# Moving the V projection of the next batch into the following turn, and re-spacing the statistics, split and finish slots in the pipelined attention and FFN kernel

A Trainium2 kernel in raw Bass, reviewed for correctness before it was run.

## The reference

~~~python
import numpy as np
import jax
import jax.numpy as jnp
def _softmax(x, axis=-1):
    return jax.nn.softmax(x, axis=axis)
def _gelu(x):
    return jax.nn.gelu(x, approximate=True)
def _silu(x):
    return jax.nn.silu(x)
def _sigmoid(x):
    return jax.nn.sigmoid(x)
def _layernorm(x, axis=-1, eps=1e-05):
    m = jnp.mean(x, axis=axis, keepdims=True)
    v = jnp.var(x, axis=axis, keepdims=True)
    return (x - m) / jnp.sqrt(v + eps)
def _scatter_add(tgt, idx, src, axis=0):
    return tgt.at[idx].add(src)
def _segment_sum(src, seg, n):
    return jax.ops.segment_sum(src, seg, n)
kernel_name = 'mk_sandwich_d1_jaxref_r8_0c12e7'
def setup_inputs(seed: int=0):
    np.random.seed(seed)
    _w = jnp.asarray
    def _L0_attn_setup():
        import jax, jax.numpy as jnp
        import numpy as np
        B, S, D, H = (2, 256, 128, 16)
        HD = D // H
        LN_EPS = 1e-05
        key = jax.random.key(seed)
        ks = jax.random.split(key, 8)
        inv = 1.0 / np.sqrt(D)
        return {'embedded': jax.random.normal(ks[0], (B, S, D), dtype=jnp.float32), 'Wq': jax.random.normal(ks[1], (D, D), dtype=jnp.float32) * inv, 'bq': jax.random.normal(ks[2], (D,), dtype=jnp.float32) * 0.01, 'Wk': jax.random.normal(ks[3], (D, D), dtype=jnp.float32) * inv, 'bk': jax.random.normal(ks[4], (D,), dtype=jnp.float32) * 0.01, 'Wv': jax.random.normal(ks[5], (D, D), dtype=jnp.float32) * inv, 'bv': jax.random.normal(ks[6], (D,), dtype=jnp.float32) * 0.01, 'gamma': jnp.ones((D,), dtype=jnp.float32), 'beta': jnp.zeros((D,), dtype=jnp.float32)}
    _L0_attn_in = _L0_attn_setup()
    def _L0_ffn_setup():
        import jax, jax.numpy as jnp
        import numpy as np
        EPS = 1e-08
        def _ternary_linear(x, w):
            alpha = jnp.mean(jnp.abs(w))
            w_t = jnp.sign(w) * (jnp.abs(w) > 0.5 * alpha).astype(w.dtype)
            w_q = w + jax.lax.stop_gradient(w_t - w)
            d = x.shape[-1]
            rms = jnp.sqrt(jnp.sum(x * x, axis=-1, keepdims=True)) / jnp.sqrt(jnp.asarray(d, x.dtype))
            x_norm = x / (rms + EPS)
            return jnp.einsum('bsd,fd->bsf', x_norm, w_q)
        key = jax.random.key(seed)
        k1, k2, k3 = jax.random.split(key, 3)
        d_model, d_ff = (128, 512)
        B, S = (4, 512)
        x = jax.random.normal(k1, (B, S, d_model), dtype=jnp.float32)
        w_up = jax.random.normal(k2, (d_ff, d_model), dtype=jnp.float32) * 0.02
        w_down = jax.random.normal(k3, (d_model, d_ff), dtype=jnp.float32) * 0.02
        return {'x': x, 'w_up': w_up, 'w_down': w_down}
    _L0_ffn_in = _L0_ffn_setup()
    _d = {'L0_attn_embedded': _L0_attn_in['embedded'], 'L0_attn_Wq': _L0_attn_in['Wq'], 'L0_attn_bq': _L0_attn_in['bq'], 'L0_attn_Wk': _L0_attn_in['Wk'], 'L0_attn_bk': _L0_attn_in['bk'], 'L0_attn_Wv': _L0_attn_in['Wv'], 'L0_attn_bv': _L0_attn_in['bv'], 'L0_attn_gamma': _L0_attn_in['gamma'], 'L0_attn_beta': _L0_attn_in['beta'], 'L0_ffn_w_up': _L0_ffn_in['w_up'], 'L0_ffn_w_down': _L0_ffn_in['w_down']}
    _x0 = _d['L0_attn_embedded']
    _d['L0_attn_embedded'] = jax.random.normal(jax.random.fold_in(jax.random.key(seed), 1), (16, 512, 128), dtype=_x0.dtype)
    del _x0
    return _d
def reference(L0_attn_embedded, L0_attn_Wq, L0_attn_bq, L0_attn_Wk, L0_attn_bk, L0_attn_Wv, L0_attn_bv, L0_attn_gamma, L0_attn_beta, L0_ffn_w_up, L0_ffn_w_down):
    def _L0_attn_ref(embedded, Wq, bq, Wk, bk, Wv, bv, gamma, beta):
        import jax, jax.numpy as jnp
        import numpy as np
        B, S, D, H = (2, 256, 128, 16)
        HD = D // H
        LN_EPS = 1e-05
        b, s, d = embedded.shape
        q = embedded @ Wq.T + bq
        k = embedded @ Wk.T + bk
        v = embedded @ Wv.T + bv
        q = q.reshape(b, s, H, HD).transpose(0, 2, 1, 3)
        k = k.reshape(b, s, H, HD).transpose(0, 2, 1, 3)
        v = v.reshape(b, s, H, HD).transpose(0, 2, 1, 3)
        qk = jnp.einsum('bhqd,bhkd->bhqk', q, k)
        qk = jnp.where(jnp.isnan(qk), -jnp.inf, qk)
        qk = qk / jnp.float32(np.sqrt(s))
        p = jax.nn.softmax(qk, axis=-1)
        p = jnp.where(jnp.isnan(p), 0.0, p)
        v = jnp.where(jnp.isnan(v), 0.0, v)
        mask = jnp.triu(jnp.ones((s, s), dtype=p.dtype), k=0)
        p = p * mask
        z = jnp.einsum('bhqk,bhkd->bhqd', p, v)
        z = z.reshape(b, s, d)
        x = embedded + z
        mu = jnp.mean(x, axis=-1, keepdims=True)
        var = jnp.mean(jnp.square(x - mu), axis=-1, keepdims=True)
        out = (x - mu) * jax.lax.rsqrt(var + LN_EPS) * gamma + beta
        return out
    def _L0_ffn_ref(x, w_up, w_down):
        import jax, jax.numpy as jnp
        import numpy as np
        EPS = 1e-08
        def _ternary_linear(x, w):
            alpha = jnp.mean(jnp.abs(w))
            w_t = jnp.sign(w) * (jnp.abs(w) > 0.5 * alpha).astype(w.dtype)
            w_q = w + jax.lax.stop_gradient(w_t - w)
            d = x.shape[-1]
            rms = jnp.sqrt(jnp.sum(x * x, axis=-1, keepdims=True)) / jnp.sqrt(jnp.asarray(d, x.dtype))
            x_norm = x / (rms + EPS)
            return jnp.einsum('bsd,fd->bsf', x_norm, w_q)
        h = jax.nn.gelu(_ternary_linear(x, w_up), approximate=False)
        return _ternary_linear(h, w_down)
    x = L0_attn_embedded
    x = x + _layernorm(_L0_attn_ref(_layernorm(x, axis=-1), L0_attn_Wq, L0_attn_bq, L0_attn_Wk, L0_attn_bk, L0_attn_Wv, L0_attn_bv, L0_attn_gamma, L0_attn_beta), axis=-1)
    x = x + _layernorm(_L0_ffn_ref(_layernorm(x, axis=-1), L0_ffn_w_up, L0_ffn_w_down), axis=-1)
    return x
_drawn_inputs = setup_inputs
def setup_inputs(seed=0):
    import zlib
    import numpy as np
    out = dict(_drawn_inputs(seed))
    spreads = {'L0_attn_gamma': (1.0, 0.2), 'L0_attn_beta': (0.0, 0.1)}
    factors = {'L0_attn_Wq': 8.0,
     'L0_attn_bq': 33.687,
     'L0_attn_Wk': 8.0,
     'L0_attn_bk': 64.0,
     'L0_attn_Wv': 3.872,
     'L0_attn_bv': 36.002}
    for name, (base, spread) in spreads.items():
        noise = np.random.default_rng([zlib.crc32(name.encode()), seed]).standard_normal(out[name].shape)
        drawn = base * np.exp(spread * noise) if base else spread * noise
        out[name] = jnp.asarray(drawn.astype(out[name].dtype))
    for name, factor in factors.items():
        out[name] = (out[name] * factor).astype(out[name].dtype)
    return out
~~~

## The kernel before

This version passed the check below.

Parts that the change does not touch are left out, as marked.

~~~python
from contextlib import ExitStack
import numpy as np
import concourse.bass as bass
from concourse import mybir
F32 = mybir.dt.float32
BF16 = mybir.dt.bfloat16
ALU = mybir.AluOpType
ACT = mybir.ActivationFunctionType
AX_X = mybir.AxisListType.X
P = 128
B, S, D = 16, 512, 128
H, HD = 16, 8
FF = 512
T = S // P
FT = FF // P
PAIRS = H // 2
QUADS = H // 4
UNITS = PAIRS * T
STEPS = QUADS * T
LEAD = 24
LAG = 4
RING = 8
Q_PART = (0, 0, 1, 1, 0, 2)
K_PART = (0, 1, 0, 1, 2, 0)
ROWS = len(Q_PART) * HD
ROWS_ALL = 2 * ROWS
ROWS_M = ROWS_ALL + 4
INV_SQRT_S = float(1.0 / np.float32(np.sqrt(S)))
LN_EPS = 1e-5
XN_BOUND = 12.0
RMS_EPS = 1e-8
DMA = 16
class Turn:
    def __init__(self, offset, reg=None):
        self.offset, self.reg = offset, reg
    def plus(self, n):
        return Turn(self.offset + n, self.reg)
    @property
# ... lines 39 to 53 left out
def build(nc, x, wq, bq, wk, bk, wv, bv, gamma, beta, w_up, w_down, out):
    with ExitStack() as ctx:
        def sb(name, shape, dt=F32):
            return ctx.enter_context(nc.sbuf_tensor(name, shape, dt))
        def sem(name):
            return ctx.enter_context(nc.semaphore(name))
        scoresT = [ctx.enter_context(nc.psum_tensor(f"scoresT{n}", [P, 2, S], F32)) for n in range(2)]
        scores = [ctx.enter_context(nc.psum_tensor(f"scores{n}", [P, S], F32)) for n in range(2)]
        sums = ctx.enter_context(nc.psum_tensor("sums", [P, S], F32))
        misc = ctx.enter_context(nc.psum_tensor("misc", [P, S], F32))
        sums_q = sums[:, :].rearrange("p (r a) -> p a r", a=S // 32)
        misc_t = misc[:, :].rearrange("p (t c) -> p t c", t=T)
        xn_dram = nc.dram_tensor("xn_dram", [B, S, D], F32).ap()
        part_dram = nc.dram_tensor("part_dram", [2, H, ROWS, S], BF16).ap()
        shift_dram = nc.dram_tensor("shift_dram", [2, 2, H // 2, S], BF16).ap()
# ... lines 69 to 171 left out
        def _(sp):
            sp.dma_start(x_in[:, :, :], x[0].rearrange("(t p) d -> p t d", p=P)).then_inc(sm["x_loaded"], DMA)
            for n, w in enumerate((wq, wk, wv)):
                sp.dma_start(w_nat[:, n, :], w).then_inc(sm["weights_in"], DMA)
# ... lines 176 to 203 left out
            def body(i):
# ... lines 205 to 232 left out
                if has(i, "prepare"):
                    wait(sp, sm["parts_stored"], prep, 12 * DMA, 12 * DMA, setup)
                    wait(sp, sm["scoresT_ready"], i, UNITS, UNITS, setup)
                    if prep.reg is None and prep.offset < 2:
                        sp.wait_ge(sm["k_zeroed"], prep.offset + 1)
                    for which, rows in ((0, q_rows), (1, k_rows)):
                        for hp in range(2):
# ... lines 240 to 249 left out
        def _(pe):
            reads = []
            def take_misc(reader):
                if reads:
                    wait(pe, *reads[-1])
                reads.append(reader)
            pe.wait_ge(sm["weights_in"], 8 * DMA)
            pe.wait_ge(sm["ident_made"], 2)
            for n in range(3):
                last = nc.tensor.transpose(misc[:, n * P:(n + 1) * P], w_nat[:, n, :], ident[:, :])
            last.then_inc(sm["w_transposed"], 1)
            pe.wait_ge(sm["w_copied"], 1)
            def setup_ff():
                pe.wait_ge(sm["ones_made"], 1)
                pe.wait_ge(sm["abs_done"], 1)
                nc.tensor.matmul(sums[:, 0:2], ones[:, :], ff_abs[:, 0, :], start=True, stop=True
                                 ).then_inc(sm["abs_summed"], 1)
                pe.wait_ge(sm["ternary_done"], 2)
                for n in range(2):
                    for t in range(FT):
# ... lines 270 to 272 left out
            def score_unit(b, s):
                pair, kt = 2 * (s // 8) + s % 2, (s // 2) % T
                if s == 0 and b.reg is None and b.offset == 0:
                    pe.wait_ge(sm["ffT_copied"], 1)
                    pe.wait_ge(sm["one_rows_in"], DMA * 2 * PAIRS)
                if s % 16 == 0:
                    wait(pe, sm["shift_loaded"], b, 4 * DMA, 2 * DMA * (s // 16 + 1))
                wait(pe, sm["exp_done"], b, UNITS, s - 1)
                for hp in range(2):
                    h = 2 * pair + hp
# ... lines 283 to 285 left out
            def max_unit(b, u, hp):
                pair, qt = u // T, u % T
                if u == 0 and hp == 0:
                    wait(pe, sm["rows_loaded"], b, 4 * DMA, 4 * DMA)
                wait(pe, sm["max_done"], b, 2 * UNITS, 2 * u - 1 + hp)
                nc.tensor.matmul(scores[hp][:, :], q_rows[b.buf][0:ROWS_ALL, pair, qt * P:(qt + 1) * P],
                                 k_rows[b.buf][0:ROWS_ALL, 2 * pair + hp, :], start=True, stop=True
                                 ).then_inc(sm["scores_ready"], 1)
            def sum_step(b, w, half):
                quad, kt = w // T, w % T
                i, g = quad % 2, quad // 2
                n = (2 * w) % RING
                first, final = i == 0 and kt == 0, i == 1 and kt == T - 1
                if half == 0:
                    if w == 0:
                        wait(pe, sm["v_placed"], b, 2, 2)
                    if first:
                        wait(pe, sm["sums_copied"], b, 2, g)
                    wait(pe, sm["masked"], b, UNITS, 2 * w + 2)
                    for j in range(4):
                        nc.tensor.matmul(sums[32 * j:32 * j + 32, kt * P:], one_only[b.buf][:, kt, i, :],
                                         probs[n + j // 2][:, j % 2, kt * P:], start=first, stop=False)
                if half == (kt < T - 1):
                    for j in range(4):
                        last = nc.tensor.matmul(sums[32 * j:32 * j + 32, kt * P:(kt + 1) * P],
                                                v_only[b.buf][:, kt, i, 4 * g + j, :], diag[n + j // 2][:, j % 2, :],
                                                start=False, stop=False)
                if half == 1:
                    if kt:
                        for j in range(4):
                            last = nc.tensor.matmul(sums[32 * j:32 * j + 32, 0:kt * P], v_one[b.buf][:, kt, i, 4 * g + j, :],
                                                    probs[n + j // 2][:, j % 2, 0:kt * P], start=False, stop=final)
                    last.then_inc(sm["summed"], 1)
            def transpose4(src, ready):
                for t in range(T):
                    last = nc.tensor.transpose(misc_t[:, t, :], src(t), ident[:, :])
                last.then_inc(sm[ready], 1)
            def shift_transpose(b, g):
                take_misc((sm["shift_copied"], b, 2, g + 1))
                wait(pe, sm["shift_lo"], b, 2, g + 1, setup)
                nc.tensor.transpose(misc[0:64, 0:64].bitcast(BF16), shift[g][:, :, :, :].rearrange(
                    "p c h t -> p (c h t)"), ident16[:, :]).then_inc(sm["shift_ready"], 1)
            def body(i):
                post, fin, prep = i.plus(-1), i.plus(-2), i.plus(2)
                reads.clear()
                if has(i.plus(-1), "prepare"):
                    reads.append((sm["v_added"], i.plus(1), 1, 1))
                elif has(i.plus(-1), "post"):
                    reads.append((sm["up_copied"], i.plus(-2), FT, FT))
                elif has(i.plus(-1), "ahead"):
                    reads.append((sm["shift_copied"], i, 2, 1))
                for s in range(UNITS):
                    if units_of_max(i, s):
                        max_unit(*units_of_max(i, s), 0)
                    if step_of(i, s):
                        sum_step(*step_of(i, s))
                    if units_of_max(i, s):
                        max_unit(*units_of_max(i, s), 1)
                    if has(i, "finish"):
                        if 2 <= s < 2 + T:
                            t = s - 2
                            if t == 0:
                                take_misc((sm["t_copied"], fin, 1, 1))
                                wait(pe, sm["gelu_done"], fin, 1, 1)
                            for f in range(FT):
                                last = nc.tensor.matmul(misc_t[:, t, :], hT[:, f, t * P:(t + 1) * P],
                                                        downT[:, f, :], start=f == 0, stop=f == FT - 1)
                            if t == T - 1:
                                last.then_inc(sm["t_ready"], 1)
                        if s == 7:
                            take_misc((sm["ssqf_copied"], fin, 1, 1))
                            wait(pe, sm["h2_done"], fin, FT, FT)
                            for f in range(FT):
                                last = nc.tensor.matmul(misc[32 * f:32 * f + 32, :], ones[:, 0:32], h2[:, f, :],
                                                        start=True, stop=True)
                            last.then_inc(sm["ssqf_ready"], 1)
                        if s == 8:
                            take_misc((sm["ssq_copied"], fin, 1, 1))
                            wait(pe, sm["ssqf_copied"], fin, 1, 1)
                            for t in range(T):
                                last = nc.tensor.matmul(misc[:, t:t + 1], ssqf[:, t * P:(t + 1) * P], ones[:, 0:1],
                                                        start=True, stop=True)
                            last.then_inc(sm["ssq_ready"], 1)
                    if s == 9 and has(i, "attend"):
                        shift_transpose(i, 1)
                    if s == 25 and has(i, "ahead"):
                        shift_transpose(i.plus(1), 0)
                    if has(i, "post"):
                        if s == 26:
                            take_misc((sm["xrT_copied"], post, 1, 1))
                            wait(pe, sm["xr_done"], post, 1, 1)
                            transpose4(lambda t: xr[:, t, :], "xrT_ready")
                        if 27 <= s < 27 + FT:
                            f = s - 27
                            take_misc((sm["up_copied"], post, FT, f + 1))
                            if f == 0:
                                wait(pe, sm["xrT_copied"], post, 1, 1)
                            nc.tensor.matmul(misc[:, :], upT[:, f * P:(f + 1) * P], xrT[:, :],
                                             start=True, stop=True).then_inc(sm["up_ready"], 1)
                    if has(i, "prepare"):
                        if s == 10:
                            take_misc((sm["xnT_copied"], prep, 1, 1))
                            wait(pe, sm["xs_done"], prep, 1, 1)
                            transpose4(lambda t: xs[:, t, :], "xnT_ready")
                        if s == 13:
                            take_misc((sm["q_copied"], prep, 1, 1))
                            wait(pe, sm["xnT_copied"], prep, 1, 1)
                            nc.tensor.matmul(misc[:, :], wT[:, 0, :], xnT[:, :], start=True, stop=True
                                             ).then_inc(sm["q_ready"], 1)
                        if s == 15:
                            take_misc((sm["k_copied"], prep, 1, 1))
                            nc.tensor.matmul(misc[:, :], wT[:, 1, :], xnT[:, :], start=True, stop=True
                                             ).then_inc(sm["k_ready"], 1)
                        if s == 31:
                            take_misc((sm["v_added"], prep, 1, 1))
                            for t in range(T):
                                last = nc.tensor.matmul(misc_t[:, t, :], xnT[:, t * P:(t + 1) * P], wT[:, 2, :],
                                                        start=True, stop=True)
                            last.then_inc(sm["v_ready"], 1)
                            if prep.reg is None and prep.offset == 0:
                                setup_ff()
                    if has(i, "attend"):
                        score_unit(i, s)
            turns(pe, body)
        @block.scalar
        def _(act):
            act.wait_ge(sm["w_transposed"], 1)
            nc.scalar.copy(wT[:, 0:2, :], misc[:, 0:2 * P].rearrange("p (n d) -> p n d", n=2))
            nc.scalar.copy(wT[:, 2, :].rearrange("p (i g c) -> p g i c", i=2, g=2),
                           misc[:, 2 * P:3 * P].rearrange("p (g i c) -> p g i c", i=2, g=2)
                           ).then_inc(sm["w_copied"], 1)
            act.wait_ge(sm["weights_in"], 8 * DMA)
            nc.scalar.copy(bv_v[:, :].rearrange("p (i g c) -> p g i c", i=2, g=2),
                           bv_b[:, :].rearrange("p (g i c) -> p g i c", i=2, g=2)).then_inc(sm["bv_done"], 1)
            def setup_ff():
                act.wait_ge(sm["ffT_done"], 1)
                nc.scalar.copy(upT[:, :], scoresT[0][:, 0, :])
# ... lines 423 to 429 left out
            def body(i):
                post, fin, prep, ahead = i.plus(-1), i.plus(-2), i.plus(2), i.plus(1)
                for s in range(UNITS):
                    if s == 19 and has(i, "attend"):
                        wait(act, sm["summed"], i, STEPS, STEPS // 2)
                        wait(act, sm["sumsT_done"], i, 2, 0)
                        nc.scalar.copy(sums_sb[0][:, :, :], sums_q).then_inc(sm["sums_copied"], 1)
                    if has(i, "finish"):
                        if s == 6:
                            wait(act, sm["t_ready"], fin, 1, 1)
                            wait(act, sm["o_done"], fin, 1, 0)
                            nc.scalar.copy(t_sb[:, :, :], misc_t).then_inc(sm["t_copied"], 1)
                        if s == 7:
                            wait(act, sm["ssqf_ready"], fin, 1, 1)
                            wait(act, sm["ssq_ready"], fin, 1, 0)
                            nc.scalar.copy(ssqf[:, :], misc[:, :]).then_inc(sm["ssqf_copied"], 1)
                        if s == 21:
                            wait(act, sm["rsd"], fin, 1, 1)
                            normalise(t_sb, t_sb, rs_d[:, 5, :], rs_d[:, 7, :], "normd")
                    if has(i, "post"):
                        if s == 3:
                            wait(act, sm["summed"], post, STEPS, STEPS)
                            wait(act, sm["sumsT_done"], post, 2, 0)
                            nc.scalar.copy(sums_sb[1][:, :, :], sums_q).then_inc(sm["sums_copied"], 1)
                        if s == 11:
                            wait(act, sm["rsa"], post, 1, 1)
                            wait(act, sm["y_done"], post, 1, 0)
                            normalise(a_out, x1, rs["a"][:, 1, :], rs["a"][:, 3, :], "norma")
                        if s == 17:
# ... lines 459 to 473 left out
                        if s == 31:
# ... lines 475 to 477 left out
                            nc.scalar.activation(hT[:, :, :], up_sb[:, :, :], ACT.Gelu
                                                 ).then_inc(sm["gelu_done"], 1)
                    if has(i, "ahead") and s in (14, 16):
                        i2 = (s - 14) // 2
                        c = 16 * i2
                        wait(act, sm["v_done"], ahead, 1, 1)
                        nc.scalar.copy(v_one[ahead.buf][:, :, i2, :, c:c + HD],
                                       v_only[ahead.buf][:, :, i2, :, c:c + HD])
                        nc.scalar.copy(v_one[ahead.buf][:, :, i2, :, c + HD:c + 2 * HD],
                                       valid[:, :].unsqueeze(2).unsqueeze(3).broadcast_to([P, T, 8, HD]))
                        nc.scalar.copy(one_only[ahead.buf][:, :, i2, c + HD:c + 2 * HD],
                                       valid[:, :].unsqueeze(2).broadcast_to([P, T, HD])).then_inc(sm["v_placed"], 1)
                    if has(i, "prepare"):
                        if s == 7:
# ... lines 492 to 495 left out
                        if s == 10:
                            wait(act, sm["xnT_ready"], prep, 1, 1)
                            wait(act, sm["v_ready"], prep, 1, 0)
                            nc.scalar.copy(xnT[:, :], misc[:, :]).then_inc(sm["xnT_copied"], 1)
                        for at, which, n in ((13, "q", 0), (15, "k", 1)):
                            if s == at:
# ... lines 502 to 523 left out
        def _(dve):
            for n in range(2):
                nc.vector.memset(k_rows[n][0:ROWS_ALL, :, :].bitcast(F32), 0.0).then_inc(sm["k_zeroed"], 1)
            def setup_ff():
                dve.wait_ge(sm["ff_in"], 2 * DMA)
                for n in range(2):
# ... lines 530 to 539 left out
                for n in range(2):
# ... lines 541 to 553 left out
                    dve.wait_ge(sm["ternary_done"], n + 1)
            def statistics(b, src, st, mv_, st_sem, mv_sem, half):
                if half == 0:
                    for t in range(T):
# ... lines 558 to 564 left out
            def quotient(b, g, half):
# ... lines 566 to 571 left out
                wait(dve, sm["sumsT_done"], b, 2, g + 1)
                nc.vector.reciprocal(inv_den[:, :, :], sums_t[g][:, :, :, HD]).then_inc(sm["inv_done"], 1)
                wait(dve, sm["x1_done"], b, 1, 0)
                wait(dve, sm["inv_done"], b, 2, g + 1)
# ... lines 576 to 580 left out
            def split_shift(b, g):
                wait(dve, sm["max_done"], b, 2 * UNITS, UNITS * (g + 1))
                wait(dve, sm["shift_ready"], b, 2, g - 1)
                nc.vector.tensor_copy(shift[g][:, 0], neg_max[:, 8 * g:8 * g + 8, :]).then_inc(sm["shift_hi"], 1)
                wait(dve, sm["shift_hi"], b, 2, g + 1)
                nc.vector.tensor_tensor(shift[g][:, 1], neg_max[:, 8 * g:8 * g + 8, :], shift[g][:, 0],
                                        ALU.subtract).then_inc(sm["shift_lo"], 1)
                wait(dve, sm["shift_lo"], b, 2, g + 1)
            def body(i):
                post, fin, prep, ahead = i.plus(-1), i.plus(-2), i.plus(2), i.plus(1)
                for s in range(UNITS):
                    if units_of_max(i, s):
                        b, u = units_of_max(i, s)
                        for hp in range(2):
                            wait(dve, sm["scores_ready"], b, 2 * UNITS, 2 * u + hp + 1)
                            nc.vector.tensor_reduce(neg_max[:, 2 * (u // T) + hp, u % T:u % T + 1], scores[hp][:, :],
                                                    AX_X, ALU.max, negate=True).then_inc(sm["max_done"], 1)
                        if u % (UNITS // 2) == UNITS // 2 - 1:
                            split_shift(b, u // (UNITS // 2))
                    if has(i, "finish"):
                        if s == 8:
                            wait(dve, sm["ssq_ready"], fin, 1, 1)
                            wait(dve, sm["msq_done"], fin, 1, 0)
                            nc.vector.tensor_copy(ssq[:, :], misc[:, 0:T]).then_inc(sm["ssq_copied"], 1)
                        if s == 11:
                            wait(dve, sm["t_copied"], fin, 1, 1)
                        if s in (11, 12):
                            wait(dve, sm["rsd"], fin, 1, 0)
                            statistics(fin, t_sb, stat["d"], mv["d"], "statd", "mvd", s - 11)
                    if has(i, "attend") and s in (24, 26):
                        quotient(i, 0, (s - 24) // 2)
                    if has(i, "post"):
                        if s in (4, 5):
                            quotient(post, 1, s - 4)
                        if s == 6:
                            wait(dve, sm["z_scaled"], post, 2, 2)
                            nc.vector.tensor_scalar(neg[:, :, :], z[:, :, :], 0.0, None, ALU.min
                                                    ).then_inc(sm["zneg_done"], 1)
                            wait(dve, sm["zneg_done"], post, 1, 1)
                            nc.vector.scalar_tensor_tensor(z[:, :, :], z[:, :, :], 0.0, neg[:, :, :],
                                                           ALU.max, ALU.add).then_inc(sm["z_done"], 1)
                        for first, second, n, src, ready in ((9, 9, "a", x1, "x1_done"), (14, 15, "b", a_out, "beta_done"),
                                                             (19, 20, "c", y[post.buf], "y_done")):
                            if s == first:
                                wait(dve, sm[ready], post, 1, 1)
                                statistics(post, src, stat[n], mv[n], "stat" + n, "mv" + n, 0)
                            if s == second:
                                statistics(post, src, stat[n], mv[n], "stat" + n, "mv" + n, 1)
                    if has(i, "ahead"):
                        if s == 13:
                            wait(dve, sm["v_added"], ahead, 1, 1)
                            wait(dve, sm["valid_done"], ahead, 1, 1)
                            wait(dve, sm["summed"], ahead, STEPS, -STEPS)
                            if ahead.reg is None and ahead.offset == 0:
                                dve.wait_ge(sm["rows_cleared"], 1)
                            for i2 in range(2):
                                c = 16 * i2
                                last = nc.vector.tensor_tensor(
                                    v_only[ahead.buf][:, :, i2, :, c:c + HD],
                                    v_tok[:, :, 64 * i2:64 * i2 + 64].rearrange("p t (h c) -> p t h c", c=HD),
                                    valid[:, :].unsqueeze(2).unsqueeze(3).broadcast_to([P, T, 8, HD]), ALU.mult)
                            last.then_inc(sm["v_done"], 1)
                    if has(i, "prepare"):
                        if s == 1:
                            wait(dve, sm["x_loaded"], prep, DMA, DMA)
                        if s in (1, 2):
                            wait(dve, sm["rs1_done"], prep, 1, 0)
                            statistics(prep, x_in, stat1, mv1, "stat1_done", "mv1_done", s - 1)
                        if s == 8:
                            wait(dve, sm["xn_done"], prep, 1, 1)
                            wait(dve, sm["xnT_ready"], prep, 1, 0)
                            nc.vector.tensor_scalar(xs[:, :, :], xn[:, :, :], -XN_BOUND, XN_BOUND, ALU.max, ALU.min
                                                    ).then_inc(sm["xs_done"], 1)
                        if s == 18:
                            wait(dve, sm["v_placed"], prep, 2, 0)
                            nc.vector.tensor_tensor(valid[:, :], rs1[:, 3, :], rs1[:, 3, :], ALU.is_equal
                                                    ).then_inc(sm["valid_done"], 1)
                        if s == 31:
                            wait(dve, sm["v_ready"], prep, 1, 1)
                            wait(dve, sm["bv_done"], Turn(0), 1, 1)
                            nc.vector.tensor_tensor(v_tok[:, :, :], misc_t, bv_v[:, :].unsqueeze(1).broadcast_to([P, T, D]),
                                                    ALU.add).then_inc(sm["v_added"], 1)
                            if prep.reg is None and prep.offset == 0:
                                setup_ff()
            turns(dve, body)
        @block.gpsimd
        def _(pool):
            nc.gpsimd.memset(ident[:, :], 0.0).then_inc(sm["ident_set"], 1)
            nc.gpsimd.memset(ident16[:, :], 0.0).then_inc(sm["ident_set"], 1)
            for n, e in enumerate((-0.5, 0.5, -1.0)):
                last = nc.gpsimd.memset(exponents[:, n, :], e)
            last.then_inc(sm["consts_set"], 1)
            nc.gpsimd.memset(ones[:, :], 1.0).then_inc(sm["ones_made"], 1)
            nc.gpsimd.memset(one_rows[:, :, :], 1.0).then_inc(sm["one_rows_set"], 1)
            pool.wait_ge(sm["ident_set"], 2)
            for m in (ident, ident16):
# ... lines 677 to 691 left out
            def rsqrt_of(b, mv_, r, eps_sem, pow_sem, done):
                nc.gpsimd.tensor_scalar(r[:, 0, :], mv_[:, :, 1], LN_EPS, None, ALU.add)
                nc.gpsimd.tensor_scalar(r[:, 2, :], mv_[:, :, 0], -1.0, None, ALU.mult).then_inc(sm[eps_sem], 1)
                wait(pool, sm[eps_sem], b, 1, 1, setup)
# ... lines 696 to 705 left out
            def split(b, n, s):
                if s == 0:
                    wait(pool, sm[("q_copied", "k_copied")[n]], b, 1, 1, setup)
                    nc.gpsimd.tensor_tensor(parts[:, 1, n, :], qk[:, n, :], parts[:, 0, n, :], ALU.subtract
                                            ).then_inc(sm["mid_done"], 1)
# ... lines 711 to 715 left out
                    wait(pool, sm["mid_left"], b, 2, n + 1, setup)
                    nc.gpsimd.tensor_tensor(parts[:, 2, n, :], qk[:, n, :], parts[:, 1, n, :], ALU.subtract
                                            ).then_inc(sm["low_done"], 1)
            def body(i):
                post, fin, prep, ahead = i.plus(-1), i.plus(-2), i.plus(2), i.plus(1)
                for s in range(UNITS):
                    if has(i, "prepare"):
                        if s == 5:
                            wait(pool, sm["mv1_done"], prep, 1, 1, setup)
                            wait(pool, sm["xn_done"], prep, 1, 0, setup)
                            wait(pool, sm["valid_done"], prep, 1, 0, setup)
                            rsqrt_of(prep, mv1, rs1, "eps1_done", "pow1_done", "rs1_done")
                        for n, slots in enumerate(((17, 19, 20), (23, 24, 25))):
                            if s in slots:
                                split(prep, n, slots.index(s))
                    if has(i, "finish"):
                        if 1 <= s < 1 + FT:
                            f = s - 1
                            wait(pool, sm["gelu_done"], fin, 1, 1, setup)
                            wait(pool, sm["ssqf_ready"], fin, 1, 0, setup)
                            nc.gpsimd.tensor_tensor(h2[:, f, :], hT[:, f, :], hT[:, f, :], ALU.mult
                                                    ).then_inc(sm["h2_done"], 1)
                        if s == 11:
                            wait(pool, sm["ssq_copied"], fin, 1, 1, setup)
                            nc.gpsimd.tensor_scalar(rs_d[:, 0, :], ssq[:, :], 1.0 / (32 * FF), None, ALU.mult
                                                    ).then_inc(sm["msq_done"], 1)
                            wait(pool, sm["msq_done"], fin, 1, 1, setup)
                            nc.gpsimd.tensor_tensor(rs_d[:, 1, :], rs_d[:, 0, :], exponents[:, 1, :], ALU.pow
                                                    ).then_inc(sm["rmsh_done"], 1)
                        if s == 14:
                            wait(pool, sm["rmsh_done"], fin, 1, 1, setup)
                            nc.gpsimd.tensor_scalar(rs_d[:, 0, :], rs_d[:, 1, :], RMS_EPS, None, ALU.add
                                                    ).then_inc(sm["rmsh_eps"], 1)
                            wait(pool, sm["rmsh_eps"], fin, 1, 1, setup)
                            nc.gpsimd.tensor_tensor(rs_d[:, 2, :], rs_d[:, 0, :], exponents[:, 2, :], ALU.pow
                                                    ).then_inc(sm["invh_done"], 1)
                            wait(pool, sm["invh_done"], fin, 1, 1, setup)
                            nc.gpsimd.tensor_tensor(rs_d[:, 3, :], rs_d[:, 2, :], rs_d[:, 2, :], ALU.mult
                                                    ).then_inc(sm["sqh_done"], 1)
                        if s == 15:
                            wait(pool, sm["mvd"], fin, 1, 1, setup)
                            wait(pool, sm["sqh_done"], fin, 1, 1, setup)
                            nc.gpsimd.tensor_scalar(rs_d[:, 6, :], mv["d"][:, :, 0], -1.0, None, ALU.mult)
                            nc.gpsimd.tensor_tensor(rs_d[:, 0, :], rs_d[:, 3, :], mv["d"][:, :, 1], ALU.mult
                                                    ).then_inc(sm["vard_done"], 1)
                            wait(pool, sm["vard_done"], fin, 1, 1, setup)
                            nc.gpsimd.tensor_scalar(rs_d[:, 1, :], rs_d[:, 0, :], LN_EPS, None, ALU.add
                                                    ).then_inc(sm["epsd"], 1)
                            wait(pool, sm["epsd"], fin, 1, 1, setup)
                            nc.gpsimd.tensor_tensor(rs_d[:, 4, :], rs_d[:, 1, :], exponents[:, 0, :], ALU.pow
                                                    ).then_inc(sm["powd"], 1)
                        if s == 19:
                            wait(pool, sm["powd"], fin, 1, 1, setup)
                            nc.gpsimd.tensor_tensor(rs_d[:, 5, :], rs_d[:, 4, :], rs_d[:, 2, :], ALU.mult
                                                    ).then_inc(sm["scaled"], 1)
                            wait(pool, sm["scaled"], fin, 1, 1, setup)
                            nc.gpsimd.tensor_tensor(rs_d[:, 7, :], rs_d[:, 6, :], rs_d[:, 5, :], ALU.mult
                                                    ).then_inc(sm["rsd"], 1)
                        if s == 26:
                            wait(pool, sm["normd"], fin, 1, 1, setup)
                            wait(pool, sm["stored"], fin, DMA, 0, setup)
                            nc.gpsimd.tensor_tensor(o_sb[:, :, :], t_sb[:, :, :], y[fin.buf][:, :, :], ALU.add
                                                    ).then_inc(sm["o_done"], 1)
                    if has(i, "post"):
                        if s == 7:
                            wait(pool, sm["z_done"], post, 1, 1, setup)
                            wait(pool, sm["res_loaded"], post, 2 * DMA, 2 * DMA, setup)
                            wait(pool, sm["norma"], post, 1, 0, setup)
                            nc.gpsimd.tensor_tensor(x1[:, :, :], xn_res[:, :, :], z[:, :, :], ALU.add
                                                    ).then_inc(sm["x1_done"], 1)
                        if s == 10:
                            wait(pool, sm["mva"], post, 1, 1, setup)
                            rsqrt_of(post, mv["a"], rs["a"], "epsa", "powa", "rsa")
                        if s == 12:
                            wait(pool, sm["norma"], post, 1, 1, setup)
                            nc.gpsimd.tensor_tensor(a_out[:, :, :], a_out[:, :, :],
                                                    gamma_b[:, :].unsqueeze(1).broadcast_to([P, T, D]), ALU.mult
                                                    ).then_inc(sm["gam_done"], 1)
                        if s == 13:
                            wait(pool, sm["gam_done"], post, 1, 1, setup)
                            nc.gpsimd.tensor_tensor(a_out[:, :, :], a_out[:, :, :],
                                                    beta_b[:, :].unsqueeze(1).broadcast_to([P, T, D]), ALU.add
                                                    ).then_inc(sm["beta_done"], 1)
                        if s == 16:
                            wait(pool, sm["mvb"], post, 1, 1, setup)
                            rsqrt_of(post, mv["b"], rs["b"], "epsb", "powb", "rsb")
                        if s == 18:
                            wait(pool, sm["normb"], post, 1, 1, setup)
                            wait(pool, sm["o_done"], post, 1, -1, setup)
                            nc.gpsimd.tensor_tensor(y[post.buf][:, :, :], x_res[:, :, :], a_out[:, :, :], ALU.add
                                                    ).then_inc(sm["y_done"], 1)
                        r = rs["c"]
                        if s == 21:
                            wait(pool, sm["mvc"], post, 1, 1, setup)
                            nc.gpsimd.tensor_scalar(r[:, 0, :], mv["c"][:, :, 1], LN_EPS, None, ALU.add)
                            nc.gpsimd.tensor_scalar(r[:, 4, :], mv["c"][:, :, 0], -1.0, None, ALU.mult)
                            nc.gpsimd.tensor_scalar(r[:, 1, :], mv["c"][:, :, 1], 1.0, None, ALU.mult
# ... lines 813 to 837 left out
_INS = ["L0_attn_embedded", "L0_attn_Wq", "L0_attn_bq", "L0_attn_Wk", "L0_attn_bk", "L0_attn_Wv", "L0_attn_bv",
        "L0_attn_gamma", "L0_attn_beta", "L0_ffn_w_up", "L0_ffn_w_down"]
def kernel(**inputs):
# ... lines 841 to 844 left out
    for name in _INS:
        a = np.ascontiguousarray(inputs[name])
        arrays[f"in_{name}_dram"] = a
        args.append(nc.dram_tensor(f"in_{name}_dram", a.shape, mybir.dt.from_np(a.dtype), kind="ExternalInput").ap())
    args.append(nc.dram_tensor("out_0_dram", (B, S, D), F32, kind="ExternalOutput").ap())
# ... lines 850 to 853 left out
~~~

## The change

The V matmul and its bias add move from slot 31 of the "prepare" stage to slot 1 of the next turn's "ahead" stage, so the end of a turn no longer carries a full trip through the `misc` bank. The list of `misc` readers that each turn inherits is reordered to match. The input statistics start one slot earlier, the q and k splits on GpSimd are spread out, and the last normalisation chain and its output add run later, so that each engine's load over the 32 slots is more even. The arithmetic stays the same.

~~~diff
--- before.py
+++ after.py
@@ -327,21 +327,28 @@
                     "p c h t -> p (c h t)"), ident16[:, :]).then_inc(sm["shift_ready"], 1)
             def body(i):
                 post, fin, prep = i.plus(-1), i.plus(-2), i.plus(2)
                 reads.clear()
-                if has(i.plus(-1), "prepare"):
-                    reads.append((sm["v_added"], i.plus(1), 1, 1))
-                elif has(i.plus(-1), "post"):
+                if has(i.plus(-1), "post"):
                     reads.append((sm["up_copied"], i.plus(-2), FT, FT))
                 elif has(i.plus(-1), "ahead"):
                     reads.append((sm["shift_copied"], i, 2, 1))
+                elif has(i.plus(-1), "prepare"):
+                    reads.append((sm["k_copied"], i.plus(1), 1, 1))
                 for s in range(UNITS):
                     if units_of_max(i, s):
                         max_unit(*units_of_max(i, s), 0)
                     if step_of(i, s):
                         sum_step(*step_of(i, s))
                     if units_of_max(i, s):
                         max_unit(*units_of_max(i, s), 1)
+                    if has(i, "ahead") and s == 1:
+                        take_misc((sm["v_added"], i.plus(1), 1, 1))
+                        wait(pe, sm["xnT_copied"], i.plus(1), 1, 1)
+                        for t in range(T):
+                            last = nc.tensor.matmul(misc_t[:, t, :], xnT[:, t * P:(t + 1) * P], wT[:, 2, :],
+                                                    start=True, stop=True)
+                        last.then_inc(sm["v_ready"], 1)
                     if has(i, "finish"):
                         if 2 <= s < 2 + T:
                             t = s - 2
                             if t == 0:
@@ -395,16 +402,10 @@
                         if s == 15:
                             take_misc((sm["k_copied"], prep, 1, 1))
                             nc.tensor.matmul(misc[:, :], wT[:, 1, :], xnT[:, :], start=True, stop=True
                                              ).then_inc(sm["k_ready"], 1)
-                        if s == 31:
-                            take_misc((sm["v_added"], prep, 1, 1))
-                            for t in range(T):
-                                last = nc.tensor.matmul(misc_t[:, t, :], xnT[:, t * P:(t + 1) * P], wT[:, 2, :],
-                                                        start=True, stop=True)
-                            last.then_inc(sm["v_ready"], 1)
-                            if prep.reg is None and prep.offset == 0:
-                                setup_ff()
+                        if s == 31 and prep.reg is None and prep.offset == 0:
+                            setup_ff()
                     if has(i, "attend"):
                         score_unit(i, s)
             turns(pe, body)
         @block.scalar
@@ -442,9 +443,9 @@
                         if s == 7:
                             wait(act, sm["ssqf_ready"], fin, 1, 1)
                             wait(act, sm["ssq_ready"], fin, 1, 0)
                             nc.scalar.copy(ssqf[:, :], misc[:, :]).then_inc(sm["ssqf_copied"], 1)
-                        if s == 21:
+                        if s == 25:
                             wait(act, sm["rsd"], fin, 1, 1)
                             normalise(t_sb, t_sb, rs_d[:, 5, :], rs_d[:, 7, :], "normd")
                     if has(i, "post"):
                         if s == 3:
@@ -626,8 +627,13 @@
                                 statistics(post, src, stat[n], mv[n], "stat" + n, "mv" + n, 0)
                             if s == second:
                                 statistics(post, src, stat[n], mv[n], "stat" + n, "mv" + n, 1)
                     if has(i, "ahead"):
+                        if s == 1:
+                            wait(dve, sm["v_ready"], ahead, 1, 1)
+                            wait(dve, sm["bv_done"], Turn(0), 1, 1)
+                            nc.vector.tensor_tensor(v_tok[:, :, :], misc_t, bv_v[:, :].unsqueeze(1).broadcast_to([P, T, D]),
+                                                    ALU.add).then_inc(sm["v_added"], 1)
                         if s == 13:
                             wait(dve, sm["v_added"], ahead, 1, 1)
                             wait(dve, sm["valid_done"], ahead, 1, 1)
                             wait(dve, sm["summed"], ahead, STEPS, -STEPS)
@@ -640,13 +646,13 @@
                                     v_tok[:, :, 64 * i2:64 * i2 + 64].rearrange("p t (h c) -> p t h c", c=HD),
                                     valid[:, :].unsqueeze(2).unsqueeze(3).broadcast_to([P, T, 8, HD]), ALU.mult)
                             last.then_inc(sm["v_done"], 1)
                     if has(i, "prepare"):
-                        if s == 1:
+                        if s == 0:
                             wait(dve, sm["x_loaded"], prep, DMA, DMA)
-                        if s in (1, 2):
+                        if s in (0, 2):
                             wait(dve, sm["rs1_done"], prep, 1, 0)
-                            statistics(prep, x_in, stat1, mv1, "stat1_done", "mv1_done", s - 1)
+                            statistics(prep, x_in, stat1, mv1, "stat1_done", "mv1_done", s // 2)
                         if s == 8:
                             wait(dve, sm["xn_done"], prep, 1, 1)
                             wait(dve, sm["xnT_ready"], prep, 1, 0)
                             nc.vector.tensor_scalar(xs[:, :, :], xn[:, :, :], -XN_BOUND, XN_BOUND, ALU.max, ALU.min
@@ -654,15 +660,10 @@
                         if s == 18:
                             wait(dve, sm["v_placed"], prep, 2, 0)
                             nc.vector.tensor_tensor(valid[:, :], rs1[:, 3, :], rs1[:, 3, :], ALU.is_equal
                                                     ).then_inc(sm["valid_done"], 1)
-                        if s == 31:
-                            wait(dve, sm["v_ready"], prep, 1, 1)
-                            wait(dve, sm["bv_done"], Turn(0), 1, 1)
-                            nc.vector.tensor_tensor(v_tok[:, :, :], misc_t, bv_v[:, :].unsqueeze(1).broadcast_to([P, T, D]),
-                                                    ALU.add).then_inc(sm["v_added"], 1)
-                            if prep.reg is None and prep.offset == 0:
-                                setup_ff()
+                        if s == 31 and prep.reg is None and prep.offset == 0:
+                            setup_ff()
             turns(dve, body)
         @block.gpsimd
         def _(pool):
             nc.gpsimd.memset(ident[:, :], 0.0).then_inc(sm["ident_set"], 1)
@@ -724,9 +725,9 @@
                             wait(pool, sm["mv1_done"], prep, 1, 1, setup)
                             wait(pool, sm["xn_done"], prep, 1, 0, setup)
                             wait(pool, sm["valid_done"], prep, 1, 0, setup)
                             rsqrt_of(prep, mv1, rs1, "eps1_done", "pow1_done", "rs1_done")
-                        for n, slots in enumerate(((17, 19, 20), (23, 24, 25))):
+                        for n, slots in enumerate(((15, 17, 19), (25, 26, 27))):
                             if s in slots:
                                 split(prep, n, slots.index(s))
                     if has(i, "finish"):
                         if 1 <= s < 1 + FT:
@@ -751,9 +752,9 @@
                                                     ).then_inc(sm["invh_done"], 1)
                             wait(pool, sm["invh_done"], fin, 1, 1, setup)
                             nc.gpsimd.tensor_tensor(rs_d[:, 3, :], rs_d[:, 2, :], rs_d[:, 2, :], ALU.mult
                                                     ).then_inc(sm["sqh_done"], 1)
-                        if s == 15:
+                        if s == 20:
                             wait(pool, sm["mvd"], fin, 1, 1, setup)
                             wait(pool, sm["sqh_done"], fin, 1, 1, setup)
                             nc.gpsimd.tensor_scalar(rs_d[:, 6, :], mv["d"][:, :, 0], -1.0, None, ALU.mult)
                             nc.gpsimd.tensor_tensor(rs_d[:, 0, :], rs_d[:, 3, :], mv["d"][:, :, 1], ALU.mult
@@ -763,16 +764,16 @@
                                                     ).then_inc(sm["epsd"], 1)
                             wait(pool, sm["epsd"], fin, 1, 1, setup)
                             nc.gpsimd.tensor_tensor(rs_d[:, 4, :], rs_d[:, 1, :], exponents[:, 0, :], ALU.pow
                                                     ).then_inc(sm["powd"], 1)
-                        if s == 19:
+                        if s == 24:
                             wait(pool, sm["powd"], fin, 1, 1, setup)
                             nc.gpsimd.tensor_tensor(rs_d[:, 5, :], rs_d[:, 4, :], rs_d[:, 2, :], ALU.mult
                                                     ).then_inc(sm["scaled"], 1)
                             wait(pool, sm["scaled"], fin, 1, 1, setup)
                             nc.gpsimd.tensor_tensor(rs_d[:, 7, :], rs_d[:, 6, :], rs_d[:, 5, :], ALU.mult
                                                     ).then_inc(sm["rsd"], 1)
-                        if s == 26:
+                        if s == 29:
                             wait(pool, sm["normd"], fin, 1, 1, setup)
                             wait(pool, sm["stored"], fin, DMA, 0, setup)
                             nc.gpsimd.tensor_tensor(o_sb[:, :, :], t_sb[:, :, :], y[fin.buf][:, :, :], ALU.add
                                                     ).then_inc(sm["o_done"], 1)
~~~

## The check

The check is the build for the chip, then a run in the instruction-level simulator with its race detector on. The run must end, and the outputs must be finite and agree with the reference within bounds. The ways it can end:

A. it passes
B. a data race: two accesses to the same memory (SBUF, PSUM or DRAM) that nothing orders, a PSUM bank conflict among them
C. a semaphore race: a wait that different increments can meet, or an increment or clear that is not ordered with a wait and can change what the wait sees
D. deadlock or hang: instructions wait on each other for ever, whether the build finds the cycle, the simulator stops, or the run times out
E. NaN or inf turns up in an output or on the way
F. wrong values: finite, but they differ from the reference by more than the check allows
G. a read of memory that was never written or still holds another tile's data, or an access out of bounds
H. the build refuses the kernel: no space, an operand or instruction that the hardware rules do not allow, or a check of the builder such as low-precision accumulation
I. the chip stops the program with an error

## The review, before the run

Turn i prepares batch i+2, runs "ahead" for i+1, attends to i, posts i-1 and finishes i-2.

**`misc` bank, inherited reader.** With V gone from slot 31, the last use of `misc` in a turn is up (slots 27–30) if it posts. Otherwise it is the shift transpose (slot 25) if it has "ahead", and otherwise k (slot 15). The new order post, ahead, prepare matches this:
- Turn -1 inherits `k_copied` of batch 0.
- Turns 0 and 1 inherit `shift_copied, i, 2, 1`.
- Turn 2 onwards inherits `up_copied` of i-2 with FT, FT. This holds for a loop turn and for the tail turns B and B+1, since B-1 and B both post.

**`misc` bank around V.** At slot 1 `take_misc((sm["v_added"], i.plus(1), 1, 1))` waits for that reader. The next taker waits on `v_added`. It is slot 2 (finish), slot 9 in turns 0 and 1, or slot 10 in turn -1. DVE reads after `wait(dve, sm["v_ready"], ahead, 1, 1)`. No overlap is left.

**`xnT` now lives across the turn edge.** ACT writes it for batch i+1 in turn i-1, slot 10, and PE reads it for V in turn i, slot 1, after `xnT_copied`. ACT overwrites it in turn i, slot 10, after `wait(act, sm["v_ready"], prep, 1, 0)`. That needs i+2 increments, for batches 0 to i+1, and the last came at slot 1 of the same turn. In turn -1 the wait needs 1, which V of batch 0 supplies.

**`v_tok`.** It is written at DVE slot 1 and read at slot 13 behind `v_added`. The next write is in the following turn. Between them, slot 18 waits on `v_placed` (prep, 2, 0), which follows `v_done`. Whenever turn i+1 has "ahead", turn i has "prepare", so that wait is always present.

**Counts.** `v_ready` and `v_added` still rise once per batch. Turn B-2 does batch B-1, and turn B-1 has no "ahead".

**Deadlock.** DVE slot 1 needs PE slot 1, where both `max_unit` calls precede V. PE slot 2 then needs DVE slot 1, which depends on nothing later. DVE slot 0 now waits on `x_loaded` after its max reductions; the first load is issued before the loop. ACT slot 25 waits on `rsd` from GpSimd slot 24, which needs `mvd` from DVE slot 12. `o_done` at slot 29 needs `normd` from ACT slot 25. The visible waits point to earlier work.

**Finish buffers.** `t_sb` is rewritten at ACT slot 6 of the next turn after `o_done`. `y[post.buf]` is rewritten at slot 18 after `o_done, post, 1, -1`. `rs_d` is rewritten only after GpSimd has waited on `normd`. `mv["d"]` is guarded by `rsd`. The GpSimd chains keep their internal waits.

**Splits.** Slots (15,17,19) and (25,26,27) keep q before k and steps 0, 1, 2. `q_copied` is at ACT slot 13 and `k_copied` at slot 15, both earlier. The split still ends inside the turn.

**Statistics.** `s // 2` gives halves 0 and 1 at slots 0 and 2. Both keep the `rs1_done` guard.

**Setup.** `setup_ff` still runs once in turn -2. Its visible lines use `sums` and `scoresT`, not `misc`, so running it before the first V is harmless unless a hidden view aliases `xnT`.

**Numerics and shapes.** V's operands, bias add and layouts are unchanged. Each V matmul has `start=True, stop=True`, so no accumulation spans the move.

**Least trusted.** The omitted SP body deserves the least trust. It queues input loads, part stores and output stores in one order, while `x_loaded` is now wanted earlier and `o_done` and the k parts arrive later. Nothing in slots 25–29 appears to need an SP transfer queued behind them, so a cycle is unlikely.

Chances: A 88%, B 4%, C 1%, D 4%, E 0.5%, F 1.5%, G 0.5%, H 0.4%, I 0.1%.

Forecast: A

## The result

The version passed the check.

## Which parts matter

Each of these was run through the same check:

- the change without its part at lines 344 to 406 (from `if has(i, "finish"):`) of the kernel before: failed with a data race ("PsumBankConflict: PSUM bank conflict (core 0): PE WRITE(misc) and the earlier DVE READ(misc) both use PSUM bank 7, partitions 0-31, and nothing orders them: the earlier instruction is DVE instruction #298 and engine PE is only synchronized with DVE instructions through #297. Two engines may not access one 2048-byte PSUM bank within the same 32-partition quadrant at the same time, reads included and whether or not their bytes overlap (here partitions 0-127 on DVE and 0-127 on PE): the bank is one single-ported RAM per partition and the hardware does not a")
- the change without its part at lines 446 to 630 (from `if s == 21:`) of the kernel before: deadlocked ("DeadlockException: Deadlock detected! / simulate(): machine quiescent with 21 timeline(s) still parked — deadlock: /   core 0 I-108: parked on SemWait { wait: SyncWait { sync_type: semaphore, id: 145, ant_name: Some("s_low_done"), wait_mode: sem_ge_imm, wait_value: Some(3), wait_reg: None }, receive_overhead_ns: 0 }")
- the change without its part at lines 644 to 664 (from `if s == 1:`) of the kernel before: deadlocked ("DeadlockException: Deadlock detected! / simulate(): machine quiescent with 27 timeline(s) still parked — deadlock: /   core 0 I-104: parked on SemWait { wait: SyncWait { sync_type: semaphore, id: 129, ant_name: Some("s_xn_done"), wait_mode: sem_ge_imm, wait_value: Some(2), wait_reg: None }, receive_overhead_ns: 0 }")

## Why

The change moves a producer and its consumer across a turn edge. PE's V matmul and DVE's bias add leave slot 31 of "prepare" in turn i-1 and arrive at slot 1 of "ahead" in turn i. It holds because every place that named the old position moved too.

**`misc` bank.** PE writes V after `take_misc((sm["v_added"], i.plus(1), 1, 1))`, which first waits for the inherited reader and then records the V add as the reader to wait for next. In a finishing turn the next taker is slot 2, only one slot later.

The run without lines 344 to 406 left V at slot 31 while the new `reads` list no longer carried `v_added`. It failed with PE WRITE(misc) against an unordered DVE READ(misc). The message says PE was synchronized only through DVE #297, with the read at #298. By reading, this fits slot 2: `max_unit` gives PE the reductions that precede the V add on DVE, but not the add itself. The message does not name the trip.

**The inherited list.** Keeping the old first branch, `reads.append((sm["v_added"], i.plus(1), 1, 1))`, beside the moved V would make PE slot 1 wait, before its V matmuls, for the add that needs them. DVE's add waits on `v_ready`, which comes after those matmuls. By reading that is a deadlock; not run.

**The DVE add in its new place.** The run without lines 446 to 630 had no V add on any slot, so nothing raised `v_added`.
- In turn -1 PE issues batch 0's V at slot 1, then waits at slot 10 in `take_misc` for that add, which never comes.
- Batch 1's q is therefore never produced, and GpSimd's split cannot run.
- `s_low_done` rises twice per batch, so the parked wait for 3 is batch 1's first split. It is a victim downstream.

**The DVE add out of its old place.** The run without lines 644 to 664 kept the slot 31 add.
- In turn -2 DVE then stops on `wait(dve, sm["v_ready"], prep, 1, 1)` before its `setup_ff()`.
- PE raises `v_ready` first in turn -1 slot 1, after its own `setup_ff()` of turn -2, which waits on `abs_done` and `ternary_done`.
- By reading, those come from DVE's `setup_ff`, though the incrementing lines are left out. Each engine is then held by something later on the other.
- The parked `s_xn_done` wait for 2 fits: batch 1's statistics belong to DVE in turn -1, which it never reaches.

**`xnT` across the edge.** It must survive from slot 10 of turn i-1 to slot 1 of turn i. `wait(act, sm["v_ready"], prep, 1, 0)` asks for i+2 increments, and the last is given in slot 1 of the same turn. By reading, `xnT_ready` gives the same order: PE's slot 10 transposes come after V on PE and behind a wait on `v_added`, so this count is not the sole guard; not run.

**Later finish chain.** `rsd` at GpSimd slot 24 precedes ACT slot 25 in the schedule, and `normd` precedes the output add at slot 29. `t_sb` and `y` are released by `o_done`, whose waits did not change.

**Not settled.** Two of the parts bundle a V edit with a slot shift: `normd` from 21 to 25, and statistics from slot 1 to slot 0. Those failures are explained by V alone, so they do not show that the shifts are needed for correctness. The new `reads` order, the split slots and the GpSimd finish slots were not run on their own. Whether the new spacing is faster is not shown.

## On a chip

The pass shows that the semaphores order the accesses in the simulator; it says nothing of time on a chip. The Trainium skill's page "PSUM — Partial Sum Buffer" says a bank collision on trn2 gives status 1004 and mostly wrong reads, so the `misc` hand-over matters there too. No chip run is shown.

## The review in hindsight

The forecast was right. The deciding step was checking the inherited reader turn by turn ("Turn -1 inherits `k_copied` of batch 0", then `shift_copied`, then `up_copied`) together with "The next taker waits on `v_added`". The run that kept V at slot 31 under the new list failed, by reading, at exactly that hand-over.

One real gap is the treatment of `setup_ff`. The review said that it still runs once in turn -2 and asked whether its buffers collide with V ("Its visible lines use `sums` and `scoresT`, not `misc`"). It did not place it in the wait order. PE's `setup_ff()` in turn -2 now stands before the first V, so a DVE wait for the first `v_ready` increment ahead of DVE's own `setup_ff()` closes a cycle, if PE's waits there are met by DVE's `setup_ff()`, as they appear to be. The run that left the old DVE add in place deadlocked in a way that fits this. The new code has no such wait, so the verdict was not affected.

The distrust of the omitted SP body was not borne out by the run.

## What to carry to other kernels

When a producer and consumer move to another stage of a software pipeline, list every place that named the old position: both engines' blocks, the bookkeeping of who last read a shared bank, and one-time setup beside the old slot. Moving only some of them gave a PSUM bank conflict in one run here and deadlocks in two. Count the semaphore for the first turns by number, and read a parked wait as a possible victim: its value, with the increments per batch, tells which batch's increment that wait is for, not which wait is to blame.
